# A change to a kernel

A Trainium2 kernel in raw Bass. Each change is traced through the code before it is run; then its result is given, and at the end why.

## The inputs

From the reference program:

~~~python
kernel_name = 'mk_flamingo_gated_d2_seqx_r4_41f237'
~~~

The reference program's inputs, by name, type and shape:

~~~text
x: float32 [2, 1024, 256]
ctx_1024: float32 [2, 77, 256]
fside_BxSxS2_0: float32 [2, 1024, 77]
g_xattn: float32 [2]
g_ffn: float32 [2]
L0_xattn_w_q: float32 [256, 256]
L0_xattn_w_k: float32 [256, 256]
L0_xattn_w_v: float32 [256, 256]
L0_xattn_w_o: float32 [256, 256]
L0_ffn_w1: float32 [1024, 256]
L0_ffn_w2: float32 [256, 1024]
L1_xattn_Wq: float32 [256, 256]
L1_xattn_bq: float32 [256]
L1_xattn_Wk: float32 [256, 256]
L1_xattn_bk: float32 [256]
L1_xattn_Wv: float32 [256, 256]
L1_xattn_bv: float32 [256]
L1_xattn_Wo: float32 [256, 256]
L1_xattn_bo: float32 [256]
L1_xattn_distance_scaling: float32 []
L1_ffn_router_w: float32 [8, 256]
L1_ffn_router_b: float32 [8]
L1_ffn_w1: float32 [8, 256, 1024]
L1_ffn_b1: float32 [8, 1024]
L1_ffn_w2: float32 [8, 1024, 256]
L1_ffn_b2: float32 [8, 256]
L1_ffn_gamma: float32 [256]
L1_ffn_beta: float32 [256]
~~~

## The kernel

This version passes the check below. Parts that the changes do not touch are left out, as marked.

~~~python
import numpy as np
from contextlib import ExitStack
import concourse.bass as bass
from concourse import mybir
F32, F16 = mybir.dt.float32, mybir.dt.float16
ALU = mybir.AluOpType
ACT = mybir.ActivationFunctionType
AX = mybir.AxisListType
B, S, D, H, KEYS, HID = 2, 1024, 256, 16, 77, 1024
HD = D // H
N = B * S
NT = N // 128
UR = 256
NU = N // UR
UPB = NU // B
DK = D // 128
FK = HID // 128
# ... lines 18 to 48 left out
def build(nc, io):
    es = ExitStack()
    with es:
# ... lines 52 to 77 left out
        tw1_raw = tw_raw[:, 0, :].rearrange("p (c n) -> p c n", c=DK)
        tw2_raw = tw_raw[:, 1, :].rearrange("p (c n) -> p c n", c=FK)
# ... lines 80 to 83 left out
        tw1, tw2 = ew1[0], ew2[0]
# ... lines 85 to 112 left out
        wsum = sb("wsum", [128, 2]); ws = sb("ws", [128, 2]); wrs = sb("wrs", [128, 2, 2])
# ... lines 114 to 133 left out
        ham = sb("ham", [128, 3, 2]); dq2 = sb("dq2", [128, NT])
        hqT = wspace[:, 1].rearrange("p a b c -> p (a b c)").bitcast(F16).rearrange("p (a j c r) -> p a j c r", a=2, j=2, c=FK)
        eh32 = h32[:, :, :].rearrange("p a (b c r) -> p (a b) c r", b=2, c=2)
        ehT = [t[:, 0:2 * FK * UR].rearrange("p (a c r) -> p a c r", a=2, c=FK) for t in pp]
        y32, xgb = [hq1[:, i, :].rearrange("p (a j d) -> p a j d", a=2, j=2) for i in (0, 1)]
        def psum(name, banks):
            return es.enter_context(nc.psum_tensor(name, [128, banks, 512], F32))
        psD2, psBE, psA = psum("psD", 2), psum("psBE", 2), psum("psA", 4)
        psD = [psD2[:, i, :] for i in range(2)]
        psQ, psV, psX = psA[:, 0, :], psA[:, 1:3, :], psA[:, 3, :]
        psG = psA[:, 2, :]
        def spread(w):
            return w[:, :, :].rearrange("p k (c g r) -> p (k c) r g", c=DK, g=GH)
        def spreaded(w):
            return w[:, :, :].rearrange("p k (c r g) -> p (k c) r g", c=DK, g=GH)
# ... lines 149 to 155 stand in the diff
            return {1: psG, 3: psA[:, 1, :], 5: psA[:, 1, :]}.get(u, psX)
        def itb(l, u):
            return psX if l == 0 and u >= NU - 4 else psQ
        def acc_(u):
            return psA[:, 2 - u % 2, :]
        def eps_(n):
            return (psD2[:, 0, :], psD2[:, 1, :], psBE[:, 0, :], psBE[:, 1, :])[n % 4]
        d_x = [sem(f"d_x{u}") for u in range(NU)]
        d_ctx = sem("d_ctx"); d_row = sem("d_row"); d_col = sem("d_col")
        d_w = {k: sem(f"d_w{k[1]}{k[0]}") for k in wraw}
        d_tw1 = sem("d_tw1"); d_tw2 = sem("d_tw2"); d_ew1 = sem("d_ew1"); d_ew2 = sem("d_ew2")
        d_dist = [sem(f"d_dist{i}") for i in (0, 1)]
        d_out = [sem(f"d_out{i}") for i in (0, 1)]
        s_const = sem("s_const")
        s_gate = sem("s_gate"); s_gsc = sem("s_gsc")
        s_abs = sem("s_abs"); s_wsp = sem("s_wsp"); s_ws = sem("s_ws"); s_tw = sem("s_tw");
# ... lines 172 to 185 left out
        A = [Stage(f"a{l}", "pq pm pmT psc ppv poT pwo pxT qhi qlo mx mTc exp phi plo norm oTh oTl res fac app xn dq q1 xTh xTl")
             for l in (0, 1)]
        F = Stage("f0", "pm1 phT pm2 pxT gelu amax q1 hTc res xn xb xTh")
# ... lines 189 to 191 left out
        def ge(eng, s, n):
            if n > 0:
                eng.wait_ge(s, n)
# ... lines 195 to 198 left out
        def _(sp):
            def load_x(u):
                sp.dma_start(xs[:, 2 * u:2 * u + 2, :],
                             io["x"][u * UR:(u + 1) * UR, :].rearrange("(t p) d -> p t d", p=128)).then_inc(d_x[u], 16)
            def load_w(l, ws_):
                for w in ws_:
                    sp.dma_start(wraw[l, w][:, :, :], io[f"w{w}{l}"].rearrange("(c p) n -> p c n", p=128)).then_inc(d_w[l, w], 16)
            def key_blocks(l):
                sp.wait_ge(s_km, l + 1)
                if l == 0:
                    sp.wait_ge(s_const, C_KTB)
                else:
                    sp.wait_ge(A[0]["psc"], 5 * NU)
                for p, t in ((0, 0), (1, 0), (2, 1)):
                    sp.dma_start(ktb[p * QB:(p + 1) * QB, :, :, :], km[:, t, :, :]).then_inc(d_ktb, 16)
            def head_pairs(l, u, p, t):
                sp.dma_start(qb[p * QB:(p + 1) * QB, u % NQ, :, :, :], t[:, u % 2, :, :]).then_inc(d_q[u % NQ], 16)
            def query_blocks(l, u):
                a, i = A[l], u % NQ
                sp.wait_ge(a["qhi"], u + 1)
                if l == 1 and u == 0:
                    sp.wait_ge(A[0]["psc"], 5 * NU)
                ge(sp, a["psc"], 5 * (u - NQ + 1))
                for p in (0, 2):
                    head_pairs(l, u, p, q[0])
                if l == 1:
                    v = bT[1][BLO:KEYS, u * UR:(u + 1) * UR]
                    sp.dma_start(qb[QL:QL + KEYS - BLO, i, :, :, :].rearrange("p g c r -> p (g c) r"),
                                 v.unsqueeze(1).to_broadcast([KEYS - BLO, GH * DK, UR])).then_inc(d_q[i], 16)
                sp.wait_ge(a["qlo"], u + 1)
                head_pairs(l, u, 1, q[1])
            def shift_rows(l, u):
                a, i = A[l], u % NQ
                sp.wait_ge(a["mTc"], u + 1)
                for r in (0, 1):
                    sp.dma_start(qb[QM + r:QM + r + 1, i, :, :, :].rearrange("p g c r -> p (g c) r"),
                                 mT[r * HH:(r + 1) * HH, u % 2, :]).then_inc(d_q[i], 16)
            sp.dma_start(ctxT[:, :, :], io["ctxT"].rearrange("(c p) k -> p c k", p=128)).then_inc(d_ctx, 16)
# ... lines 237 to 240 left out
            sp.dma_start(distN[:, :, :], io["distN"].rearrange("(t p) k -> p t k", p=128)).then_inc(d_dist[0], 16)
            load_w(0, "v")
            load_x(2)
            sp.dma_start(distT[:, :], io["distT"]).then_inc(d_dist[1], 16)
            for u in (3, 4):
                load_x(u)
            key_blocks(0)
            query_blocks(0, 0)
            load_x(5)
            shift_rows(0, 0)
            load_x(6)
            query_blocks(0, 1)
            load_x(7)
            for o, name in ((bc[:, 0:2], "g_xattn"), (bc[:, 2:4], "g_ffn"), (bc[:, 4:5], "dscale"),
                            (bc[:, NSC:NSC + D], "gamma"), (bc[:, NSC + D:], "beta"), (orow[:, 0, :], "bo"),
# ... lines 256 to 274 stand in the diff
            sp.wait_ge(s_bias, 2)
            sp.dma_start(bb[KEYS:128, :], bT[1][0:BLO, :]).then_inc(d_bb, 16)
            key_blocks(1)
            sp.wait_ge(F["phT"], 2 * NU)
            sp.wait_ge(F["amax"], NU)
            sp.dma_start(ew1_raw[:, :, :], io["ew1"][0].rearrange("(c p) n -> p c n", p=128)).then_inc(d_ew1, 16)
            sp.dma_start(ew2_raw[:, :, :], io["ew2"][0].rearrange("(c p) n -> p c n", p=128)).then_inc(d_ew2, 16)
            for u in range(NU):
                query_blocks(1, u)
                shift_rows(1, u)
            for u in range(NU - 1):
                sp.wait_ge(E["out"], u + 1)
                sp.dma_start(io["out"][u * UR:(u + 1) * UR, :].rearrange("(t p) d -> p t d", p=128),
                             y32[:, u % 2, :, :]).then_inc(d_out[u % 2], 16)
            u = NU - 1
            for j in (0, 1):
                sp.wait_ge(E["out"], u + 1 + j)
                sp.dma_start(io["out"][u * UR + j * 128:u * UR + (j + 1) * 128, :], y32[:, 1, j, :]).then_inc(d_out[1], 16)
            sp.wait_ge(d_out[0], 16 * NU // 2)
            sp.wait_ge(d_out[1], 16 * (NU // 2 + 1))
# ... lines 295 to 434 left out
        def _(act):
            a_ = nc.scalar.activation
            def tables_k(l):
                act.wait_ge(s_kp, l + 1)
                ge(act, s_km, l)
                for c in range(DK):
                    src = psQ[:, c * 256:c * 256 + B * KEYS]
                    if l == 0:
                        i = a_(k32[:, c, :], src, ACT.Copy, scale=SK)
                    else:
                        i = a_(k32[:, c, :], src, ACT.Identity, scale=SK, bias=bks[:, c:c + 1])
                i.then_inc(s_k32, 1)
            def tables_v(l):
                act.wait_ge(s_vp, l + 1)
                ge(act, s_v, l)
                a_(v32[:, :, :], psA[0:KEYS, 1 - l, :].rearrange("p (b d) -> p b d", b=B), ACT.Copy,
                   scale=SV).then_inc(s_v32, 1)
            def xT_hi(stage, u, bank=psX):
                act.wait_ge(stage["pxT"], u + 1)
                a_(xTs[:, u, 0, :, :], bank[:, :].rearrange("p (c r) -> p c r", c=DK), ACT.Copy).then_inc(stage["xTh"], 1)
            def ln0_transposed(u):
                act.wait_ge(L0["pxT"], u + 1)
                a_(xTf[:, u, :, :].rearrange("p c r -> p (c r)"), (psG if u == 1 else lnb(u))[:, :],
                   ACT.Copy).then_inc(L0["xT"], 1)
            act.wait_ge(s_const, C_ONES)
            a_(epsc[:, 0:1], epsc[:, 1:2], ACT.Copy)
            def weights_hi(l, w):
                act.wait_ge(d_w[l, w], 16)
                if w == "q":
                    a_(spreaded(wq1p), spread(wraw[l, w]), ACT.Copy, scale=SW).then_inc(s_wqp, 1)
                else:
                    a_(whl[l, w][0][:, :, :], wraw[l, w][:, :, :], ACT.Copy, scale=SW).then_inc(s_sph, 1)
            def keys_spread(l):
                act.wait_ge(d_w[l, "k"], 16)
                ge(act, s_kp, l)
                a_(spreaded(wkp), spread(wraw[l, "k"]), ACT.Copy).then_inc(s_wkp, 1)
            def ln0_applied(u):
                act.wait_ge(L0["fac"], u - 1)
                ge(act, L0["pxT"], u - 1)
                for j in (0, 1):
                    i = a_(xn[:, u % 2, j, :], xs[:, 2 * u + j, :], ACT.Identity, scale=lns[:, u % 4, 5, j:j + 1],
                           bias=lns[:, u % 4, 7, j:j + 1])
                i.then_inc(L0["xn"], 1)
            keys_spread(0)
            act.wait_ge(d_w[0, "q"], 16)
            a_(spreaded(wqp), spread(wraw[0, "q"]), ACT.Copy).then_inc(s_wqp, 1)
            tables_k(0)
            ln0_transposed(0)
            def log_distance(i):
                act.wait_ge(d_dist[i], 16)
                t, b_ = ((distN, epsc[:, 1:2]), (distT, epsc[0:KEYS, 1:2]))[i]
                a_(t, t, ACT.Ln, bias=b_).then_inc(s_ln, 1)
            def setup(s, r):
                if (s, r) in ((1, 4), (2, 4), (3, 1)):
                    ln0_transposed(2 * s + 1)
                if s < 3 and r == 4:
# ... lines 491 to 504 stand in the diff
                    act.wait_ge(s_ln, 2)
                    act.wait_ge(s_gsc, 3)
                    a_(bN[:, t, :], distN[:, t, :], ACT.Copy, scale=dcol[:, 0:1])
                if s == 6 and r in (1, 4):
                    a_(bT[0][:, c], distT[:, c], ACT.Copy, scale=dcol[0:KEYS, 0:1]).then_inc(s_bt, 1)
                if s in (4, 5) and r == 3:
# ... lines 511 to 516 stand in the diff
                    act.wait_ge(d, 16)
                    act.wait_ge(F["pm1"], 2 * NU) if s == 3 else act.wait_ge(F["pm2"], NU)
                n = w[0].shape[1] // 2
                i = r // 3
                a_(w[0][:, i * n:(i + 1) * n, :], raw[:, i * n:(i + 1) * n, :], ACT.Copy, scale=SW).then_inc(s_sph, 1)
            def queries_hi(l, u):
                a = A[l]
                act.wait_ge(a["pq"], u + 1)
                ge(act, a["psc"], 5 * (u - 2) + 1)
                if l == 0:
                    i = a_(q[0][:, u % 2, :, :].rearrange("p c r -> p (c r)"), psQ[:, :], ACT.Copy, scale=SW)
                else:
                    for c in range(DK):
                        i = a_(q[0][:, u % 2, c, :], psQ[:, c * UR:(c + 1) * UR], ACT.Identity, bias=bqs[:, c:c + 1])
                i.then_inc(a["qhi"], 1)
            def outputs_hi(l, u):
# ... lines 533 to 535 left out
                a_((oTf[:, u % 2, :, :], oTs[:, u % 2, 0, :, :])[l], psX[:, :].rearrange("p (c r) -> p c r", c=DK),
                   ACT.Copy).then_inc(a["oTh"], 1)
            def normalised(l, u):
# ... lines 539 to 548 left out
                for j in (0, 1):
                    i = a_(out[:, j, :], xs[:, 2 * u + j, :], ACT.Identity, scale=lns[:, n % 4, 5, j:j + 1],
                           bias=lns[:, n % 4, 7, j:j + 1])
                i.then_inc(a["app" if l == 0 else "xn"], 1)
            def rounded(u):
                a = A[0]
                act.wait_ge(a["xn"], u + 1)
                for j in (0, 1):
                    i = a_(xn[:, u % 2, j, :], xn[:, u % 2, j, :], ACT.Identity, scale=am[:, 2, j:j + 1],
                           bias=epsc[:, 4:5])
                i.then_inc(a["q1"], 1)
            def shifts(l, u):
# ... lines 561 to 563 left out
                a_(mT[:, u % 2, :], psBE[0:H, 0, 0:UR], ACT.Identity, scale=1.0 / SM,
                   bias=epsc[0:H, 6:7]).then_inc(a["mTc"], 1)
            def exponent(l, u, r):
                a, n = A[l], 5 * u + r
                if 0 <= u < NU:
                    act.wait_ge(a["psc"], n + 1)
                    ge(act, a["plo"], n - 3)
                    a_(p32[:, n % 4, :, :], psD[n % 2][0:KR, :].rearrange("p (t r) -> p t r", t=2),
                       ACT.Exp, scale=1.0 / SSC).then_inc(a["exp"], 1)
            def high(l, u, r):
                a, n = A[l], 5 * u + r
                if 0 <= u < NU:
                    act.wait_ge(a["exp"], n + 1)
                    ge(act, a["ppv"], 2 * (u - 1))
                    a_(ph[:, u % 2, 2 * r:2 * r + 2, :], p32[:, n % 4, :, :], ACT.Copy).then_inc(a["phi"], 1)
            def attn_slot(l, s):
                a = A[l]
                for r in range(6):
                    if l == 0:
                        setup(s, r)
                    if l == 1 and s in (3, 4) and r in (1, 4):
                        expert_weights(s, r)
                    u, k = (s - 2, r + 3) if r < 2 else (s - 1, r - 2)
                    if r < 5:
                        exponent(l, u, k)
                        high(l, *((u, k - 1) if k > 0 else (u - 1, 4)))
                    if r == 1 and 0 <= s - 5 < NU:
                        if l == 0:
                            u = s - 5
                            act.wait_ge(a["pxT"], u + 1)
                            a_(xTs[:, u, 0, :, :],
                               itb(l, u)[:, 0:256].bitcast(F16).rearrange("p (c r) -> p c r", c=DK),
# ... lines 596 to 607 stand in the diff
                        queries_hi(l, s + 1)
                    if l == 0 and r == 4 and s == NU - 1:
# ... lines 610 to 618 stand in the diff
                if l == 0 and 0 <= s - 4 < NU:
                    rounded(s - 4)
                if l == 0 and s == NU + 1:
                    ternary_transposed(0, (0,))
                if l == 0 and s > NU + 1:
# ... lines 624 to 629 stand in the diff
                    for j in halves:
                        n = 2 * u + j
                        act.wait_ge(f["pm1"], n + 1)
                        act.wait_ge(A[0]["dq"], u + 1)
                        if n == 0:
                            act.wait_ge(s_bias, 2)
                        if u > 0:
                            act.wait_ge(f["amax"], u)
                            act.wait_ge(f["q1"], 2 * u)
                        a_(h32[:, j, :], hps(n), ACT.Gelu, scale=dq1[:, n:n + 1]).then_inc(f["gelu"], 1)
            def ternary_rounded(u):
                f = F
                for j in (0, 1):
                    n = 2 * u + j
                    act.wait_ge(f["amax"], u + 1)
                    ge(act, f["phT"], n - 3)
                    a_(hq[u % 2][:, j, :], h32[:, j, :], ACT.Identity, scale=ham[:, 2, j:j + 1],
                       bias=epsc[:, 4:5]).then_inc(f["q1"], 1)
            def ternary_transposed(u, halves=(0, 1)):
                f = F
                if 0 <= u < NU:
                    for j in halves:
                        act.wait_ge(f["phT"], 2 * u + j + 1)
                        ge(act, f["pm2"], u - 1)
                        a_(hqT[:, u % 2, j, :, :], hTps(j), ACT.Identity, bias=epsc[:, 5:6]).then_inc(f["hTc"], 1)
            def ternary_first(s):
                ternary_hidden(s)
# ... lines 657 to 663 stand in the diff
                    act.wait_ge(f["pxT"], u + 1)
                    a_(xTf[:, u, :, :].rearrange("p c r -> p (c r)"), psX[:, :], ACT.Copy).then_inc(f["xTh"], 1)
            def ternary_slot(s):
                ternary_first(s)
                ternary_second(s)
            def expert_hidden(u, steps=range(4)):
                e = E
                if u == 0:
                    act.wait_ge(s_spl, 5)
                act.wait_ge(A[1]["ppv"], min(2 * (NU - 1 + u), 2 * NU))
                ge(act, e["pm2"], u - 1)
                for r in steps:
                    n = 4 * u + r
                    act.wait_ge(e["pm1"], n + 1)
                    ge(act, e["hlo"], n - 3)
                    for i2 in (0, 1):
                        c = 2 * r + i2
                        i = a_(ehT[0][:, u % 2, c, :], eps_(n)[:, i2 * UR:(i2 + 1) * UR], ACT.Relu,
                               scale=1.0 / SW, bias=b1s[:, c:c + 1])
                        i = a_(eh32[:, n % 4, i2, :], eps_(n)[:, i2 * UR:(i2 + 1) * UR], ACT.Relu,
# ... lines 684 to 688 left out
            tables_v(0)
# ... lines 690 to 696 left out
            for s in range(1, 5):
                attn_slot(0, NU + s)
                ternary_second(s)
# ... lines 700 to 718 left out
        def _(dve):
# ... lines 720 to 745 left out
            def xT_lo(stage, u, bank=psX):
                dve.wait_ge(stage["xTh"], u + 1)
                v.tensor_tensor(xTs[:, u, 1, :, :], bank[:, :].rearrange("p (c r) -> p c r", c=DK),
                                xTs[:, u, 0, :, :], ALU.subtract).then_inc(stage["xTl"], 1)
            def split_keys(l):
                dve.wait_ge(s_k32, l + 1)
                link(v.tensor_copy(ksp[0][:, :, :], k32[:, :, :]))
                link(v.tensor_tensor(ksp[1][:, :, :], k32[:, :, :], ksp[0][:, :, :], ALU.subtract))
            def keys_masked(l):
                ge(dve, d_ktb, 3 * 16 * l)
                for p in (0, 1):
                    for r in (0, 1):
                        i = v.tensor_scalar(km[:, p, :, r * KEYS:(r + 1) * KEYS],
                                            ksp[p][:, :, :].rearrange("p c (b k) -> p (c b) k", b=B), pmask[:, r:r + 1],
                                            None, ALU.mult)
                i.then_inc(s_km, 1)
# ... lines 762 to 768 left out
            def tables_v(l, step):
                if step == 0:
                    dve.wait_ge(s_v32, l + 1)
                    ge(dve, s_vop, 4 * l)
                    link(v.tensor_copy(vsp[0][:, :, 0:D], v32[:, :, :]))
                    v.tensor_tensor(vsp[1][:, :, 0:D], v32[:, :, :], vsp[0][:, :, 0:D], ALU.subtract).then_inc(s_v, 1)
                    return
                b, hf = divmod(step - 1, 2)
                dve.wait_ge(s_vop, 4 * l + step)
                for p in (0, 1):
                    src = (psG, psX)[l][0:KR, p * 240:(p + 1) * 240].rearrange("p (t s d) -> p t s d", t=TPH, s=SLOTS)
                    i = v.tensor_tensor((vo, vlo)[p][:, b, hf, :, :, 0:HD], src,
                                        vm[:, :, :].unsqueeze(3).to_broadcast([KR, TPH, SLOTS, HD]), ALU.mult)
                i.then_inc(s_vo, 1 + l)
                if l == 0:
                    v.tensor_scalar(vo[:, b, hf, :, :, HD], vm[:, :, :], SM * SONE, None, ALU.mult).then_inc(s_vo, 1)
# ... lines 785 to 790 left out
            def split_low(k, raw, hl):
                dve.wait_ge(s_sph, k)
                v.scalar_tensor_tensor(hl[1][:, :, :], raw[:, :, :], SW, hl[0][:, :, :],
# ... lines 794 to 801 left out
            split_keys(0)
# ... lines 803 to 805 left out
            keys_masked(0)
# ... lines 807 to 841 left out
            def ternary_round(k, i):
                raw, w = [t[:, :, :].rearrange("p c n -> p (c n)")[:, i * 512:(i + 1) * 512]
                          for t in ((tw1_raw, tw1), (tw2_raw, tw2))[k]]
                dve.wait_ge(s_ws, 1)
                link(v.tensor_scalar(w, raw, wrs[:, 1, k:k + 1], None, ALU.is_lt))
                v.scalar_tensor_tensor(w, raw, wrs[:, 0, k:k + 1], w, ALU.is_gt, ALU.subtract).then_inc(s_tw, 1)
# ... lines 848 to 852 left out
            def expert_weights_low(k, i):
                raw, w = ((ew1_raw, ew1), (ew2_raw, ew2))[k]
                c = slice(i * w[0].shape[1] // 2, (i + 1) * w[0].shape[1] // 2)
                dve.wait_ge(s_sph, 1 + 2 * k + i + 1)
                v.scalar_tensor_tensor(w[1][:, c, :], raw[:, c, :], SW, w[0][:, c, :], ALU.mult,
# ... lines 858 to 911 left out
            def attn_slot(l, s, ln):
                a = A[l]
                for r in range(6):
                    j, k = divmod(r, 3)
                    if s < NU:
                        n = 6 * s + r
                        hn = (6, 6, 4)[k]
                        dve.wait_ge(a["pm"], n + 1)
                        if r == 0:
                            ge(dve, a["pmT"], s - 1)
                        pairs = mx[:, s % 2, j * H:(j + 1) * H].rearrange("p (e q) -> p q e", e=2)
                        v.tensor_reduce(pairs[:, MP[k][0]:MP[k][1]:MP[k][2], :],
                                        psBE[:, n % 2, 0:hn * KEYS].rearrange("p (q e k) -> p q e k", e=2, k=KEYS),
                                        AX.X, ALU.max).then_inc(a["mx"], 1)
                    if r == 0 and 0 <= s - 3 < NU:
# ... lines 927 to 933 stand in the diff
                    if r == 5 and s + 1 < NU:
                        queries_lo(l, s + 1)
                    u = s - 3
                    if r == 3 and l == 1 and 0 <= u < NU:
                        dve.wait_ge(a["oTh"], u + 1)
                        v.tensor_tensor(oTs[:, u % 2, 1, :, :], psX[:, :].rearrange("p (c r) -> p c r", c=DK),
                                        oTs[:, u % 2, 0, :, :], ALU.subtract).then_inc(a["oTl"], 1)
                    if r == 4 and l == 0 and 0 <= s - 4 < NU:
                        quantise(l, s - 4)
                    if r in (2, 4) and l == 1 and NU < s < NU + 3:
                        expert_hidden(s - NU - 1, (r - 2, r - 1))
                    if l == 0 and s < 4:
                        ln0_steps(s, r)
                    if l == 0 and s == 3 and r in (0, 2, 5):
                        small_columns(r)
                    if l == 0 and s == 1 and 1 <= r < 5:
                        if r == 1:
                            dve.wait_ge(s_const, C_VM)
                        tables_v(l, r)
# ... lines 953 to 961 left out
            def ternary_first(s):
                f = F
                u = s
                if u < NU:
                    g = ham
                    for j in (0, 1):
                        n = 2 * u + j
                        dve.wait_ge(f["gelu"], n + 1)
                        i = v.tensor_reduce(g[:, 0, j:j + 1], h32[:, j, :], AX.X, ALU.max, apply_absolute_value=True)
                    link(i)
                    for j in (0, 1):
                        i = v.tensor_scalar(g[:, 1, j:j + 1], g[:, 0, j:j + 1], EPS, 1.0 / 127.0, ALU.max, ALU.mult)
                    link(i)
                    ge(dve, f["q1"], 2 * u)
                    v.reciprocal(g[:, 2, :], g[:, 1, :]).then_inc(f["amax"], 1)
                    for j in (0, 1):
                        n = 2 * u + j
                        v.tensor_scalar(dq2[:, n:n + 1], g[:, 1, j:j + 1], ws[:, 1:2], gate[:, 2:3], ALU.mult, ALU.mult)
                if 5 <= s < 9:
                    if s == 5:
                        dve.wait_ge(A[0]["ppv"], 2 * NU)
                    tables_v(1, s - 4)
            def ternary_second(s):
                f = F
                u = s - 2
                if 0 <= u < NU:
                    x_u = xs[:, 2 * u:2 * u + 2, :]
                    dve.wait_ge(f["pm2"], u + 1)
                    for j in (0, 1):
                        n = 2 * u + j
                        i = v.scalar_tensor_tensor(x_u[:, j, :], psG[:, j * D:(j + 1) * D], dq2[:, n:n + 1],
                                                   x_u[:, j, :], ALU.mult, ALU.add)
                    i.then_inc(f["res"], 1)
                    dve.wait_ge(f["res"], u + 1)
                    stats(2 * NU + u, x_u)
            def ternary_slot(s):
                ternary_first(s)
                ternary_second(s)
# ... lines 1000 to 1045 left out
                n = 4 * NU + u
                y = y32[:, u % 2, :, :]
                dve.wait_ge(e["fac"], u + 1)
                for j in (0, 1):
                    i = v.scalar_tensor_tensor(y[:, j, :], y[:, j, :], mv[:, n % 4, j, 0:1], gg[:, :], ALU.subtract, ALU.mult)
                link(i)
                dve.wait_ge(e["xgb"], u + 1)
                for j in (0, 1):
                    i = v.scalar_tensor_tensor(y[:, j, :], y[:, j, :], lns[:, n % 4, 5, j:j + 1], xgb[:, u % 2, j, :],
                                               ALU.mult, ALU.add)
                i.then_inc(e["out"], 1)
            queries_lo(0, 0)
            for s in range(NU + 1):
                attn_slot(0, s, NU)
                if s == 0:
# ... lines 1061 to 1075 stand in the diff
            attn_slot(1, 0, 3 * NU)
            ternary_slot(NU + 1)
            keys_high(1, 2)
            attn_slot(1, 1, 3 * NU)
            ternary_slot(NU + 2)
            keys_high(1, 3)
            attn_slot(1, 2, 3 * NU)
            ternary_slot(NU + 3)
            for s in range(3, NU + 1):
                attn_slot(1, s, 3 * NU)
            attn_slot(1, NU + 1, 3 * NU)
            attn_slot(1, NU + 2, 3 * NU)
            attn_slot(1, NU + 3, 3 * NU)
            expert_sum(0)
            expert_hidden(2, (0, 1))
# ... lines 1091 to 1107 left out
        def _(pe):
# ... lines 1109 to 1116 left out
            def tables_k(l):
                pe.wait_ge(d_ctx, 16)
                pe.wait_ge(s_wkp, l + 1)
                if l == 1:
                    pe.wait_ge(A[0]["qlo"], NU)
                    pe.wait_ge(A[0]["xTh"], NU - 5)
# ... lines 1123 to 1127 left out
            def tables_v(l):
                pe.wait_ge(d_w[l, "v"], 16)
                if l == 1:
                    pe.wait_ge(d_col, 16 * 4)
                    pe.wait_ge(A[0]["xTh"], NU - 4)
                    pe.wait_ge(s_k32, 2)
                for b in range(B):
                    o = psA[0:KEYS, 1 - l, b * D:(b + 1) * D]
                    for k in range(DK):
                        i = mm(o, ctxT[:, k, b * KEYS:(b + 1) * KEYS], wraw[l, "v"][:, k, :],
                               start=(b == 0 and k == 0), stop=(b == 1 and k == DK - 1 and l == 0))
                    if l == 1:
                        i = mm(o, ones32[0:1, 0:KEYS], bv_r[:, :], start=False, stop=(b == 1))
                i.then_inc(s_vp, 1)
            def tables_vo(l, k):
# ... lines 1143 to 1147 left out
                if l == 1:
                    pe.wait_ge(A[0]["xTh"], NU)
                    pe.wait_ge(F["xTh"], k + 1)
# ... lines 1151 to 1166 left out
            def scores(l, u, r):
# ... lines 1168 to 1170 left out
                if r == 0:
                    pe.wait_ge(d_q[u % NQ], QN[l] * (u // NQ + 1) + l * QN[0] * len(range(u % NQ, NU, NQ)))
                    if u == 0:
                        if l == 1:
                            pe.wait_ge(F["gelu"], 2 * NU)
# ... lines 1176 to 1193 left out
            def maxima(l, u, r):
# ... lines 1195 to 1208 left out
                if l == 1:
                    mm(psBE[:, n % 2, 0:hn * KEYS], idm[:, :],
                       bN[:, 2 * u + j:2 * u + j + 1, :].to_broadcast([128, hn, KEYS]), start=True, stop=False)
                    first = False
                for hf, c0, c1, o0 in (((0, 0, 6, 0),), ((1, 4, 6, 0), (0, 6, 8, 2), (1, 6, 8, 4)), ((1, 0, 4, 0),))[k]:
                    i = mm(psBE[:, n % 2, o0 * KEYS:(o0 + c1 - c0) * KEYS], q[0][:, u % 2, hf, j * 128:(j + 1) * 128],
# ... lines 1215 to 1263 left out
            def queries(l, u):
# ... lines 1265 to 1267 left out
                ge(pe, a["xTh"], u - 5)
# ... lines 1269 to 1277 left out
            def input_transposed(l, u):
                a = A[l]
                if not 0 <= u < NU:
                    return
                if itb(l, u) is psX:
                    pe.wait_ge(a["res"], min(u + 2, NU))
                else:
                    pe.wait_ge(a["qhi"], min(u + 6, NU))
                    pe.wait_ge(a["qlo"], min(u + 6, NU))
                pe.wait_ge(a["q1"] if l == 0 else a["xn"], u + 1)
                if l == 0 and u == NU - 5:
                    pe.wait_ge(s_k32, 2)
                ge(pe, a["xTh"], u)
                if l == 1:
                    ge(pe, a["xTl"], u)
                if l == 0:
                    for j in (0, 1):
                        for c in range(DK):
                            i = tr(itb(l, u)[:, (c * UR + j * 128) // 2:(c * UR + j * 128) // 2 + 64].bitcast(F16),
                                   low16(xn[:, u % 2, j, c * 128:(c + 1) * 128]), id16[:, :])
                    i.then_inc(a["pxT"], 1)
                else:
                    x_transposes(xnk[:, 2 * u:2 * u + 2, :], a["pxT"], itb(l, u))
            def outputs_transposed(l, u):
# ... lines 1302 to 1304 left out
                if u == 0:
                    pe.wait_ge((L0["xT"], F["xTh"])[l], NU)
                pe.wait_ge(a["norm"], u + 1)
                ge(pe, a["res"], u)
                if l == 0 and u >= NU - 2:
                    pe.wait_ge(a["xTh"], u - 1)
# ... lines 1311 to 1317 left out
                i.then_inc(a["poT"], 1)
            def shifts_transposed(l, u):
                a = A[l]
                pe.wait_ge(a["mx"], 6 * (u + 1))
                ge(pe, a["mTc"], u)
                for j in (0, 1):
                    i = tr(psBE[:, 0, j * 128:(j + 1) * 128], mx[:, u % 2, j * H:j * H + 128], id32[:, :])
                i.then_inc(a["pmT"], 1)
            def attn_slot(l, s):
                a = A[l]
                for r in range(6):
                    if s < NU:
                        maxima(l, s, r)
                    if r < 2:
# ... lines 1332 to 1338 stand in the diff
                            ln0_transposes(1)
                        if r == 1:
                            tables_v(0)
                    if r == 2:
                        outputs_transposed(l, s - 3)
                    if r == (1 if l == 0 and s == 1 else 3) and s + 1 < NU:
                        before(l, s + 1)
                        queries(l, s + 1)
                    if l == 0 and r == 3 and s == NU - 1:
# ... lines 1348 to 1356 stand in the diff
                    if r in (2, 4) and l == 1 and NU < s < NU + 3:
                        expert_hidden(s - NU - 1, (r - 2, r - 1))
                    if l == 0 and s == 1 and 1 <= r < 5:
                        tables_vo(l, r - 1)
                    if l == 0 and (s, r) in ((1, 3), (2, 3), (3, 0)):
                        ln0_transposes(2 * s + 1)
                    if l == 0 and s == 4 and r == 0:
                        pe.wait_ge(s_abs, 2)
                        pe.wait_ge(A[0]["qhi"], 5)
                        pe.wait_ge(A[0]["qlo"], 5)
                        mm(psQ[:, 0:2], ones32[:, :], wsum[:, :], start=True, stop=True).then_inc(s_wsp, 1)
                    if r == 4 and 0 <= s - 3 < NU:
# ... lines 1369 to 1382 stand in the diff
                pe.wait_ge((L0["xT"], F["xTh"])[l], u + 1)
                if u == 0:
                    if l == 0:
                        pe.wait_ge(s_wqp, 1)
                        pe.wait_ge(s_k32, 1)
                    if l == 1:
                        pe.wait_ge(s_spl, 1)
                        pe.wait_ge(s_wqp, 2)
                    if l == 1:
                        pe.wait_ge(s_const, C_IDM)
                        pe.wait_ge(s_bias, 2)
                        pe.wait_ge(F["hTc"], 2 * NU)
                        pe.wait_ge(F["gelu"], 2 * NU)
            def ternary_hidden(u, halves=(0, 1)):
                f = F
                if u < NU:
                    for j in halves:
                        n = 2 * u + j
                        pe.wait_ge(A[0]["xTh"], u + 1)
# ... lines 1402 to 1410 stand in the diff
                                       tw1[:, k, c * 512:(c + 1) * 512], start=(k == 0), stop=(k == DK - 1))
                        i.then_inc(f["pm1"], 1)
            def ternary_transposed(u, halves=(0, 1)):
                f = F
                if 0 <= u < NU:
                    for j in halves:
                        n = 2 * u + j
                        if n == 0:
                            pe.wait_ge(s_v32, 2)
                        if n == 1:
                            pe.wait_ge(A[0]["norm"], NU)
                        pe.wait_ge(f["q1"], n + 1)
                        ge(pe, f["hTc"], 2 * u - 1 + j)
                        for c in range(FK):
                            i = tr(hTps(j)[:, c, :], low16(hq[u % 2][:, j, c * 128:(c + 1) * 128]), id16[:, :])
                        i.then_inc(f["phT"], 1)
            def ternary_first(s):
                ternary_hidden(s)
                if 5 <= s < 9:
                    tables_vo(1, s - 5)
                ternary_transposed(s - 1)
            def ternary_second(s):
                f = F
                u = s - 2
                if 0 <= u < NU:
                    if u == 0:
                        pe.wait_ge(s_tw, 8)
                    pe.wait_ge(f["hTc"], 2 * u + 2)
                    ge(pe, f["res"], u)
                    for j in (0, 1):
                        for c in range(FK):
                            i = mm(psG[:, j * D:(j + 1) * D], hqT[:, u % 2, j, c, :], tw2[:, c, :],
                                   start=(j == 0 and c == 0), stop=(j == 1 and c == FK - 1))
                    i.then_inc(f["pm2"], 1)
                u = s - 4
                if 0 <= u < NU:
                    pe.wait_ge(f["xn"], u + 1)
                    if 1 <= u < 5:
                        pe.wait_ge(s_vo, 8 + 2 * (u - 1) + 1)
                    ge(pe, f["xTh"], u)
                    x_transposes(xn[:, u % 2, :, :], f["pxT"], psX)
            def ternary_slot(s):
                ternary_first(s)
                ternary_second(s)
            def expert_hidden(u, steps=range(4)):
                e = E
                if u == 0:
                    pe.wait_ge(s_spl, 5)
                    pe.wait_ge(A[1]["mTc"], NU)
                pe.wait_ge(A[1]["xTl"], u + 1)
                xh, xl = parts(u)
                for r in steps:
                    n = 4 * u + r
                    ge(pe, e["relu"], n - 3)
# ... lines 1465 to 1495 left out
            for s in range(1, 5):
                attn_slot(0, NU + s)
                ternary_second(s)
# ... lines 1499 to 1524 left out
def kernel(**inputs):
# ... lines 1526 to 1528 left out
    arrays = {
# ... lines 1530 to 1537 left out
        "tw1": a["L0_ffn_w1"].T, "tw2": a["L0_ffn_w2"].T,
# ... lines 1539 to 1546 left out
    io = {k: nc.dram_tensor(f"in_{k}", v.shape, mybir.dt.from_np(v.dtype), kind="ExternalInput").ap()
          for k, v in arrays.items()}
    io["out"] = nc.dram_tensor("out_0", (N, D), F32, kind="ExternalOutput").ap()
    build(nc, io)
    r = run_bass_kernel_spmd(nc, [{f"in_{k}": v for k, v in arrays.items()}], core_ids=[0])
    return r.results[0]["out_0"].reshape(_OUT[0])
~~~

## The check

Each version is built for the chip and then run in the instruction-level simulator with its race detector on. The run must end, and the outputs must be finite and agree with the reference within bounds. A version can fail by a data race, a semaphore race, a deadlock, NaN or inf, wrong values, a read of memory that it has not written, or a refusal by the build. The simulator fills memory that was never written with NaN and refuses most reads of bytes that still belong to an earlier tile.

## Change 1, to the kernel above

~~~diff
--- before.py
+++ after.py
@@ -149,7 +149,7 @@
         def low16(t):
             return t.bitcast(F16).rearrange("p (n two) -> p n two", two=2)[:, :, 0]
         def hps(n):
-            return (psD2 if n > 0 and n % 2 == 0 else psBE)[:, :, :].rearrange("p b c -> p (b c)")
+            return (psBE, psD2)[n % 2][:, :, :].rearrange("p b c -> p (b c)")
         def hTps(j):
             return psA[:, j, :][:, :].bitcast(F16)[:, 0:FK * 128].rearrange("p (c r) -> p c r", c=FK)
         def lnb(u):
@@ -256,19 +256,19 @@
                             (orow[:, 1, :], "b2")):
                 sp.dma_start(o, io[name].to_broadcast([128, o.shape[1]])).then_inc(d_row, 16)
             load_w(0, "o")
-            sp.dma_start(tw1_raw[:, :, :], io["tw1"].rearrange("(c p) n -> p c n", p=128)).then_inc(d_tw1, 16)
             shift_rows(0, 1)
             query_blocks(0, 2)
+            sp.dma_start(tw1_raw[:, :, :], io["tw1"].rearrange("(c p) n -> p c n", p=128)).then_inc(d_tw1, 16)
             for o, name in ((bq_c, "bq"), (bk_c, "bk")):
                 sp.dma_start(o[:, :], io[name].rearrange("(g r) c -> r g c", g=GH)).then_inc(d_col, 16)
             for o, name in ((b1_c, "b1"), (bv_r, "bv")):
                 sp.dma_start(o[:, :], io[name]).then_inc(d_col, 16)
+            shift_rows(0, 2)
+            query_blocks(0, 3)
             sp.dma_start(tw2_raw[:, :, :], io["tw2"].rearrange("(c p) n -> p c n", p=128)).then_inc(d_tw2, 16)
             load_w(1, "kv")
-            shift_rows(0, 2)
-            query_blocks(0, 3)
+            shift_rows(0, 3)
             load_w(1, "qo")
-            shift_rows(0, 3)
             for u in range(4, NU):
                 query_blocks(0, u)
                 shift_rows(0, u)
@@ -491,14 +491,9 @@
                     ln0_applied(2 * s + 2)
                 if s in (1, 2) and r == 1:
                     ln0_applied(2 * s + 1)
-                if s == 2 and r == 5:
+                if s == 2 and r == 4:
                     act.wait_ge(d_row, 16 * 7)
                     a_(gate[:, :], bc[:, 0:4], ACT.Tanh).then_inc(s_gate, 1)
-                if s in (2, 3) and r == 5:
-                    k = s - 2
-                    raw, w, d = ((tw1_raw, tw1, d_tw1), (tw2_raw, tw2, d_tw2))[k]
-                    act.wait_ge(d, 16)
-                    a_(w[:, :, :], raw[:, :, :], ACT.Abs, accum_out=wsum[:, k:k + 1]).then_inc(s_abs, 1)
                 t = slice(r // 3 * NT // 2, (r // 3 + 1) * NT // 2)
                 c = slice(r // 3 * N // 2, (r // 3 + 1) * N // 2)
                 if s == 5 and r in (1, 4):
@@ -511,6 +506,10 @@
                     weights_hi(1, "qo"[s - 4])
                 if s == 6 and r == 3:
                     keys_spread(1)
+            def ternary_sum(k):
+                raw, w, d = ((tw1_raw, tw1, d_tw1), (tw2_raw, tw2, d_tw2))[k]
+                act.wait_ge(d, 16)
+                a_(w[:, :, :], raw[:, :, :], ACT.Abs, accum_out=wsum[:, k:k + 1]).then_inc(s_abs, 1)
             def expert_weights(s, r):
                 raw, w, d = ((ew1_raw, ew1, d_ew1), (ew2_raw, ew2, d_ew2))[s - 3]
                 if r == 1:
@@ -596,12 +595,14 @@
                                ACT.Identity, bias=epsc[:, 5:6]).then_inc(a["xTh"], 1)
                         else:
                             xT_hi(a, s - 5, itb(l, s - 5))
-                    if l == 0 and (s, r) == (NU + 1, 1):
-                        ternary_hidden(0, (1,))
+                    if l == 0 and (s, r) == (NU + 1, 2):
+                        ternary_hidden(0, (0,))
                     if l == 0 and (s, r) == (NU + 2, 1):
                         ternary_transposed(0, (1,))
                     if r == 2 and 0 <= s - 3 < NU:
                         outputs_hi(l, s - 3)
+                    if l == 0 and (s, r) == (NU + 1, 2):
+                        ternary_hidden(0, (1,))
                     if r == 3 and 0 <= s - 4 < NU:
                         normalised(l, s - 4)
                     if r == 4 and s + 1 < NU:
@@ -610,9 +611,9 @@
                         tables_k(1)
                     if l == 0 and r == 4 and s == NU:
                         tables_v(1)
-                        ternary_hidden(0, (0,))
                     if r == 4 and l == 0 and s > NU:
-                        ternary_rounded(s - NU - 1)
+                        if s < NU + 3:
+                            ternary_rounded(s - NU - 1)
                         ternary_hidden(s - NU)
                     if r in (2, 4) and l == 1 and NU < s < NU + 3:
                         expert_hidden(s - NU - 1, (r - 2, r - 1))
@@ -624,6 +625,8 @@
                     ternary_transposed(s - NU - 1)
                 if s < NU:
                     shifts(l, s)
+                if l == 0 and s in (2, 3):
+                    ternary_sum(s - 2)
             def ternary_hidden(u, halves=(0, 1)):
                 f = F
                 if u < NU:
@@ -657,7 +660,7 @@
                 ternary_transposed(s - 1)
             def ternary_second(s):
                 f = F
-                if 4 <= s < NU:
+                if 2 <= s < NU:
                     ternary_rounded(s)
                 u = s - 4
                 if 0 <= u < NU:
@@ -927,7 +930,7 @@
                         divide(l, s - 3)
                     if r == (1 if s < NU else 0) and 0 <= s - 4 < (NU - 1, NU)[l]:
                         residual_stats(l, s - 4, ln)
-                    if l == 0 and r == 2 and s > NU:
+                    if l == 0 and r == 2 and NU < s < NU + 3:
                         ternary_first(s - NU - 1)
                     if r == 1 and l == 1 and 0 <= s - 5 < NU:
                         xT_lo(a, s - 5, itb(l, s - 5))
@@ -1061,15 +1064,16 @@
                     tables_v(0, 0)
             for s in range(1, 5):
                 attn_slot(0, NU + s, NU)
+                if s > 1:
+                    ternary_first(s)
+                ternary_second(s)
+                if s == 3:
+                    split_keys(1)
                 if s == 4:
-                    ternary_first(4)
-                ternary_second(s)
-            split_keys(1)
-            tables_v(1, 0)
+                    keys_masked(1)
+                    tables_v(1, 0)
             for s in range(5, NU + 1):
                 ternary_slot(s)
-                if s == 5:
-                    keys_masked(1)
                 if s in (6, 7):
                     keys_high(1, s - 6)
             queries_lo(1, 0)
@@ -1332,7 +1336,7 @@
                         scores(l, s - 2, r + 3)
                     elif r < 5:
                         scores(l, s - 1, r - 2)
-                    if r == 0:
+                    if r == 0 and (l == 1 or s != NU + 1):
                         input_transposed(l, s - 5)
                     if l == 0 and s == 0:
                         if r == 0:
@@ -1348,9 +1352,10 @@
                         tables_k(1)
                     if l == 0 and r == 3 and s == NU:
                         tables_v(1)
-                    if l == 0 and (s, r) in ((NU, 3), (NU + 1, 0)):
-                        ternary_hidden(0, (s - NU,))
-                    if r == 3 and l == 0 and s > NU:
+                    if l == 0 and (s, r) == (NU + 1, 1):
+                        ternary_hidden(0, (1,))
+                        input_transposed(0, s - 5)
+                    if r == 3 and l == 0 and s > NU + 1:
                         ternary_hidden(s - NU)
                     if l == 0 and (s, r) == (NU + 2, 1):
                         ternary_transposed(0, (1,))
@@ -1369,14 +1374,17 @@
                         if s == 3 and l == 0:
                             pe.wait_ge(d_w[0, "o"], 16)
                         project(l, s - 3)
-                if l == 0 and s == NU + 1:
-                    ternary_transposed(0, (0,))
                 if l == 0 and s > NU + 1:
                     ternary_transposed(s - NU - 1)
                 values(l, s - 2, 0)
                 if s < NU:
                     shifts_transposed(l, s)
                 values(l, s - 2, 1)
+                if l == 0 and s == NU:
+                    ternary_hidden(0, (0,))
+                if l == 0 and s == NU + 1:
+                    ternary_hidden(1)
+                    ternary_transposed(0, (0,))
                 if l == 0 and s < 3:
                     ln0_transposes(2 * s + 2)
             def before(l, u):
@@ -1402,9 +1410,9 @@
                         if n == 0:
                             pe.wait_ge(s_tw, 4)
                             pe.wait_ge(A[0]["mTc"], NU)
-                        if n == 2:
+                        if n == 1:
                             pe.wait_ge(A[0]["exp"], 5 * NU)
-                        ge(pe, f["gelu"], n - 1 if n > 1 else n)
+                        ge(pe, f["gelu"], n - 1)
                         for c in (0, 1):
                             for k in range(DK):
                                 i = mm(hps(n)[:, c * 512:(c + 1) * 512], xTs[:, u, 0, k, j * 128:(j + 1) * 128],
~~~

### Trace

1. Hunks in order.
- `hps(n)`: even n on psBE, odd n on psD2 (was: n=0 and odd on psBE, other even n on psD2).
- SP: the tw1, tw2, `load_w(1,"kv")` and `load_w(1,"qo")` DMAs move later; `shift_rows(0,3)` now precedes "qo".
- ACT setup: the gate Tanh moves to slot 2 r=4. The Abs sums become `ternary_sum(k)`, run after `shifts` in slots 2 and 3.
- ACT slot 9 (NU=8): both halves of `ternary_hidden(0)` at r=2, around `outputs_hi`. In-slot `ternary_rounded` only for s<11; `ternary_second` rounds for 2<=s<8.
- DVE: in-slot `ternary_first` only in slots 9 and 10, then after the slot for s=2,3,4. `split_keys(1)` after s=3; `keys_masked(1)` and `tables_v(1,0)` after s=4.
- PE: hidden n=0 at the end of slot 8. n=1 in slot 9 r=1, followed by `input_transposed(0,4)`. `ternary_hidden(1)` and the first half transpose at the end of slot 9. The `exp` wait goes from n==2 to n==1, and the gelu wait becomes n-1 throughout.

2. PSUM reuse by `hps`. n=0 writes psBE after `mTc >= 8`. `shifts(7)` reads psBE after pmT 8, which waits on mx 48, so both the maxima reads and the shift read are over. n=1 writes psD2: its last printed attention reader is `exponent(7,4)`, and `pe.wait_ge(A[0]["exp"], 5 * NU)` now sits at n==1. `scores(0,7,4)` is issued before it in r=1. n=2 returns to psBE with gelu>=1, meaning half 0 was read. n=3 returns to psD2 with gelu>=2. A middle trip, n=9, waits for 8, which covers n=7. The last, n=15, waits for 14, covering n=13. Both two-bank buffers are guarded at distance two.

3. Is the handover to layer 1 still right, now that n=15 ends on psD2 and n=14 on psBE? `scores` at l==1, u==0 waits `F["gelu"], 2 * NU`, and `before(1,0)` waits the same 16. That covers both buffers whichever half ends last.

4. Slot 9, cycle test. PE r=0 issues scores 38, r=1 scores 39, then hidden n=1 needs exp 40. ACT r=1 issues `exponent(7,4)` before its own `pxT >= 5` wait, so it does not stand behind the PE. That exponent also needs plo 36; Pool's low steps are left out, but this exponent kept its place. `input_transposed(0,4)` waits res>=6, q1>=5, xTh>=4. res 6 is `residual(0,5)` at the end of DVE slot 8, q1 5 is `rounded(4)` at the end of ACT slot 8. Neither is behind new work.

5. ACT r=2: `high(7,4)`, then gelu n=0 on pm1>=1 (PE slot 8), then `outputs_hi(6)`, then gelu n=1 on pm1>=2. PE `outputs_transposed(6)` waits xTh>=5, supplied at ACT r=1, and norm 7, which `divide(0,6)` presumably gives in its unchanged place. psX is thus read before being overwritten. DVE `ternary_first(0)` at r=2 waits gelu 2, with no dependency on PE's slot end.

6. ACT r=4: `ternary_rounded(0)` needs amax 1, present from DVE r=2; q1 becomes 2. `ternary_hidden(1)` needs pm1 3 and 4. PE issues those after `project(6)` and both `values(7)` calls. Could those values wait on ACT work behind `ternary_hidden(1)`? The last high part, `high(7,4)`, is at r=2, and project needs oTh 7, also at r=2. Pool's low part is not behind an ACT wait later than gelu 2. PE then waits gelu 1 and 2, available. No cycle. The PE half transpose waits q1>=1 and s_v32>=2; ACT drains it after r=4.

7. Slot 10. PE `input_transposed(0,5)` needs res 7, given by `residual(0,6)` at the end of DVE slot 9. `ternary_transposed(0,(1,))` needs norm 8 and q1 2. PE r=3 `ternary_hidden(2)` needs gelu 3 and 4, from ACT slot 9 r=4. ACT r=4 rounds u=1 (amax 2 from DVE r=2), then computes gelu 5 and 6 after q1>=4. At the end PE and ACT transpose u=1. DVE then runs `ternary_first(2)` on gelu 6 to give amax 3, and ACT `ternary_second(2)` rounds u=2 to q1=6. PE `ternary_second(2)` gives pm2 1.

8. Slot 11. ACT does not round u=2 twice, because `s < NU + 3` is false. Gelu for u=3 needs amax 3 and q1 6, both met. PE `ternary_transposed(2)` needs q1 5 and 6. ACT's copy needs pm2>=1, from step 7. DVE `ternary_first(3)` follows, then ACT rounds u=3. Slot 12 repeats with gelu 9 and 10 and amax 5. q1 receives exactly two increments per u: u=0,1 inside slots, u=2..7 in `ternary_second`. amax likewise: u=0,1 inside, 2,3,4 after, 5..7 in `ternary_slot`.

9. Is h32, hq or ham overwritten early? Gelu for u waits q1>=2u, so h32 was consumed; DVE's amax>=u closes the reduction side. hq[0] at n=4 waits phT>=1, at n=5 phT>=2. `ge(dve, f["q1"], 2 * u)` protects ham[:,2]. dq2 columns for u=s-2 were written two calls earlier, with `link` between.

10. SP and the Abs sums. ACT end of slot 2 waits d_tw1, issued after `query_blocks(0,2)`: qhi 3 and qlo 3 come from slot 1. End of slot 3 waits d_tw2, behind `shift_rows(0,2)` (mTc 3, `shifts` precedes `ternary_sum`) and `query_blocks(0,3)` (qhi 4, slot 2 r=4; qlo 4, slot 2 r=5). Its psc term is 5*(4-NQ), NQ unprinted; even at NQ=2 it asks 10, and scores(1,4) is in PE slot 3 r=1. PE slot 4 r=0 then obtains s_abs 2. "qo" waits mTc 4, raised before `ternary_sum(1)`; `weights_hi(1,"q")` follows in slot 4. The Tanh needs all seven d_row transfers, queued before `shift_rows(0,1)`.

11. Early key tables. `split_keys(1)` waits s_k32 2 (slot 7). `keys_masked(1)` waits d_ktb 48, the readers of the old km; ksp's printed readers are DVE, and attention maxima and scores have ended by slot 11. `tables_v(1,0)` keeps s_v32 2 and s_vop 4 and its point after s=4. Aliases of ksp in the omitted allocations cannot be read.

12. Weighing: the riskiest new access is hidden n=1 writing psD2 in slot 9 beside the last exponent; the exp>=40 wait moved to n==1 closes it. The wait graph through slots 9 to 12 has no cycle in the printed lines, and counts balance. Residual risk lies in omitted DVE placements and aliases. A pass is forecast.

Verdict before the run: it passes the check (chance of passing: 85 in 100).

### Result

The version failed with a data race.

~~~text
PsumBankConflict: PSUM bank conflict (core 0): PE WRITE(psA) and the earlier Activation READ(psA) both use PSUM bank 7, partitions 0-31, and nothing orders them: the earlier instruction is Activation instruction #207 and engine PE is only synchronized with Activation instructions through #206.
Prior Instruction I-1671 : ACT Activation wait:S[pxT_a0]>=8 out=[dt.float16@xTf_set+7168:[[8192, 128], [1, 512]]] in=[dt.float16@psA_set+3072:[[4096, 128], [1, 512]], dt.float32@epsc_set+5:[[7, 128], [1, 1]], 1, 0] func=ActivationFunctionType.Identity  update:S[xTh_a0]++1
Current Instruction I-5008 :  PE Matmult wait:S[xn_f0]>=1 out=[dt.float32@psA_set+1536:[[2048, 128], [1, 128]]] in=[dt.float32@id32_set:[[128, 128], [1, 128]], dt.float32@xn_set:[[1024, 128], [1, 128]]] start_tensor_calc=True stop_tensor_calc=True is_transpose=True tile_size=(128, 128) tile_position=(0, 0) 
~~~

## Trying a fix

The message sets a PE transpose into `psX` (bank 7, waiting `xn_f0>=1`) against Activation #207, the copy out of `psX` for u=7 that raises `xTh_a0` to 8. The writer is `x_transposes(..., psX)` in `ternary_second(4)`; the reader is slot 12, r=1. Before the change, `ternary_rounded(3)` ran in ACT slot 12, r=4, so PE `ternary_transposed(3)`, waiting q1 8, also learned that the copy was over. The new bounds `s < NU + 3` and `2 <= s < NU` round u=3 after slot 11, ahead of #207. PE's other waits, gelu 8 and hTc 6, are older too. A repair can make PE wait for xTh 8 at the first of these transposes; restoring the late rounding would undo the change. Other printed `psX` writers already have their own waits.

~~~diff
--- before.py
+++ after.py
@@ -1453,4 +1453,6 @@
                 u = s - 4
                 if 0 <= u < NU:
+                    if u == 0:
+                        pe.wait_ge(A[0]["xTh"], NU)
                     pe.wait_ge(f["xn"], u + 1)
                     if 1 <= u < 5:
~~~

`xTh` of layer 0 reaches 8 exactly at the copy that the message names, so the wait orders the PE write behind it. The copy needs only `pxT >= 8`, issued by PE in slot 12, r=0, and ACT does not need this later transpose to reach it; no cycle arises. No count changes. What remains is a second ordering lost by the earlier rounding or key tables, likely in left-out lines if anywhere. A pass is more likely than not. Chance of passing: 83 in 100.

The patched version passed the check.

The run confirms that the added wait orders the first layer-0 ternary transposes into `psX` behind the copy, and that no deadlock or further fault shows; the patched version was not run on a chip. It cures the fault: the wait names the increment on the reading copy itself and stands only at u == 0. It gives up only the overlap that raced and keeps the early rounding and the rest of the change. Restoring the late rounding of u=3 would have undone only that part of the change, not all of it.

## Why change 1 failed

Two engines on one PSUM bank and quadrant must be ordered, whatever the dtype in which each views it; the check and the Trainium skill's PSUM page both rest on this. The kernel before the change had that order by accident, through a wait meant for `hq`: ACT's queue put the copy ahead of the increment. The page gives a hardware error and wrong data when such accesses overlap, so a chip is exposed too.

The trace in hindsight. Step 8 fell short, though its counts hold. It says "Slot 12 repeats" and checks that `q1` gets two increments per u. It never asks what else `q1` >= 8 had proved while its increment stood behind the copy in ACT's queue. Steps 7 and 8 follow the moved rounding only for deadlock and for counts.

No step visited the PE's `ternary_second(4)`, where u is 0 for `x_transposes`. Step 5 tests `psX` reuse for `outputs_transposed(6)` alone. A list of `psX` users from slot 12 on would have shown `x_transposes` guarded by `xn` >= 1 and an empty `ge`. The printed PE waits on layer 0's `xTh` in slot 12 ask 7, in `input_transposed(0, 7)`, and 5, in `ternary_hidden(4)`; neither reaches 8. The lines that raise `F["xn"]` are left out, but the message shows that the wait for `xn` >= 1 does not bring PE past Activation #206.

Step 12 calls the psD2 write the riskiest access, though `exp` >= 40 closes it, and says nothing of bank 7. It places the residual risk in omitted DVE placements and aliases, while the order that was lost, from the copy through `q1` to the PE, stands in printed PE and ACT lines.

To carry over. When an instruction that raises a semaphore moves earlier on its engine, list the earlier instructions that its old position placed before the increment, and check that every PSUM bank or SBUF buffer whose reuse relied on a wait for that increment is still ordered by some other path.
